# A change to a kernel

A Trainium2 kernel in Tile for eight cores. Each change is traced through the code before it is run; then its result is given, and at the end why.

## The inputs

From the reference program:

~~~python
kernel_name = 'mk_seq_preln_d1_jaxref_r4_55715e'
~~~

The reference program's inputs, by name, type and shape, before any split over the cores:

~~~text
L0_attn_x: bfloat16 [16, 512, 256]
L0_attn_ln0_w: bfloat16 [256]
L0_attn_ln0_b: bfloat16 [256]
L0_attn_ln1_w: bfloat16 [4, 256]
L0_attn_ln1_b: bfloat16 [4, 256]
L0_attn_ln2_w: bfloat16 [4, 256]
L0_attn_ln2_b: bfloat16 [4, 256]
L0_attn_time_decay: bfloat16 [4, 256]
L0_attn_time_first: bfloat16 [4, 256]
L0_attn_tmk: bfloat16 [4, 256]
L0_attn_tmv: bfloat16 [4, 256]
L0_attn_tmr: bfloat16 [4, 256]
L0_attn_Wk: bfloat16 [4, 256, 256]
L0_attn_Wv: bfloat16 [4, 256, 256]
L0_attn_Wr: bfloat16 [4, 256, 256]
L0_attn_Wo: bfloat16 [4, 256, 256]
L0_attn_cmk: bfloat16 [4, 256]
L0_attn_cmr: bfloat16 [4, 256]
L0_attn_Wck: bfloat16 [4, 1024, 256]
L0_attn_Wcv: bfloat16 [4, 256, 1024]
L0_attn_Wcr: bfloat16 [4, 256, 256]
L0_ffn_Wc: bfloat16 [256, 32, 4]
L0_ffn_bc: bfloat16 [32, 4]
L0_ffn_W1: bfloat16 [32, 4, 256, 32]
L0_ffn_b1: bfloat16 [32, 4, 32]
L0_ffn_W2: bfloat16 [32, 4, 256, 32]
L0_ffn_b2: bfloat16 [32, 4, 256]
~~~

## The kernel

This version passes the check below.

~~~python
from concourse import mybir
import concourse.bass as bass
F32 = mybir.dt.float32
BF = mybir.dt.bfloat16
F16 = mybir.dt.float16
A = mybir.AluOpType
AF = mybir.ActivationFunctionType
L, T, C, FF, NB = 4, 512, 256, 1024, 2
EPS = 1e-5
P0 = -12000.0
BIG = 1e30
LN16 = 2.772588722239781
RMIN = -36.0
def input_shard_spec():
    return {"L0_attn_x": (("core_a", "core_b", "hbm"), None, None)}
def kernel(tc, ins, outs):
    from contextlib import ExitStack
    with ExitStack() as st:
        _build(tc, ins, outs, st)
def _build(tc, ins, outs, st):
    nc = tc.nc
    v, g, s, pe = nc.vector, nc.gpsimd, nc.scalar, nc.tensor
    out = outs[0]
    ins = {k: a[tuple(slice(None) for _ in a.shape)] for k, a in ins.items()}
    out = out[:, :, :]
    X = {k[len("L0_attn_"):]: a for k, a in ins.items() if k.startswith("L0_attn_")}
    M = {k[len("L0_ffn_"):]: a for k, a in ins.items() if k.startswith("L0_ffn_")}
    cst = st.enter_context(tc.sbuf_pool(name="cst", bufs=1))
    wk = st.enter_context(tc.sbuf_pool(name="wk", bufs=2))
    psA = st.enter_context(tc.psum_pool(name="psA", bufs=4))
    psF = st.enter_context(tc.psum_pool(name="psF", bufs=4))
    def pa(dt=F32, name="pa"):
        return psA.tile([128, 512 if dt is F32 else 1024], dt, name=name, tag="pa")
    def pf(dt=F32, name="pf"):
        return psF.tile([128, 512 if dt is F32 else 1024], dt, name=name, tag="pf")
    s.preload_act_table_set("natural_log_exp_and_others")
    x0 = [cst.tile([128, 4, C], BF, name=f"x0_{b}") for b in range(NB)]
    for b in range(NB):
        nc.sync.dma_start(out=x0[b][:], in_=X["x"][b].rearrange("(i p) c -> p i c", p=128))
    lnw0 = cst.tile([128, C], BF, name="lnw0")
    lnb0 = cst.tile([128, C], BF, name="lnb0")
    nc.scalar.dma_start(out=lnw0[:], in_=X["ln0_w"].partition_broadcast(128))
    nc.scalar.dma_start(out=lnb0[:], in_=X["ln0_b"].partition_broadcast(128))
    PN = ["ln1_w", "ln1_b", "ln2_w", "ln2_b", "time_decay", "time_first", "tmk", "tmv", "tmr", "cmk", "cmr"]
    prow = cst.tile([44, C], BF, name="prow")
    for i, n in enumerate(PN):
        nc.scalar.dma_start(out=prow[4 * i:4 * i + 4, :], in_=X[n])
    WS = (("Wk", 256, 256), ("Wv", 256, 256), ("Wr", 256, 256), ("Wo", 256, 256), ("Wck", 1024, 256), ("Wcr", 256, 256),
          ("Wcv", 256, 1024))
    W = {}
    def load_layer(l):
        for n, rows, cols in WS:
            t = wk.tile([128, cols // 128, rows], BF, name="w" + n, tag="w" + n, bufs=2)
            W[n, l] = t
            nc.sync.dma_start_transpose(out=t[:], in_=X[n][l])
    def w_(n, l, kt, lo, hi):
        return W[n, l][:, kt, lo:hi]
    load_layer(0)
    load_layer(1)
    w1 = cst.tile([128, 2, 128, 32], BF, name="w1")
    for dh in range(2):
        nc.sync.dma_start(out=w1[:, dh], in_=M["W1"].rearrange("e s (p h) f -> h p (e s) f", h=2)[dh])
    w2 = wk.tile([128, 32, 8, 32], BF, name="w2", tag="w2", bufs=1)
    for e4 in range(4):
        nc.sync.dma_start(out=w2[32 * e4:32 * e4 + 32],
                          in_=M["W2"].rearrange("e s (p h) f -> s p e h f", h=8)[e4])
    w2t = cst.tile([128, 32, 256], BF, name="w2t")
    wc = cst.tile([128, 2, 128], BF, name="wc")
    nc.sync.dma_start(out=wc[:], in_=M["Wc"].rearrange("(h p) e s -> p h (e s)", p=128))
    b2n = cst.tile([128, 256], BF, name="b2n")
    nc.sync.dma_start(out=b2n[:], in_=M["b2"].rearrange("e s d -> (e s) d"))
    b2p = cst.tile([128, 8, 32], BF, name="b2p")
    g.tensor_copy(b2p[:], b2n[:].rearrange("p (q k) -> p k q", k=8))
    LB = cst.tile([3, 128], BF, name="LB")
    RT = cst.tile([3, 512], BF, name="RT")
    tief = cst.tile([1, 512], F32, name="tief")
    tieh = cst.tile([1, 512], BF, name="tieh")
    tiel = cst.tile([1, 512], BF, name="tiel")
    g.memset(LB[:], 1.0)
    nc.sync.dma_start(out=LB[0:1], in_=M["bc"].rearrange("e s -> (e s)").unsqueeze(0))
    g.iota(tief[:].rearrange("p (a b) -> p a b", b=32), pattern=[[0, 16], [1, 32]], base=0, channel_multiplier=0,
           allow_small_or_imprecise_dtypes=True)
    g.tensor_scalar(tief[:], tief[:], 1e-6 / 31.0, 0.0, A.mult, A.add)
    g.tensor_copy(tieh[:], tief[:])
    g.tensor_tensor(tiel[:], tief[:], tieh[:], A.subtract)
    g.memset(RT[:], 1.0)
    nc.sync.dma_start(out=RT[1:2], in_=tieh[:])
    nc.sync.dma_start(out=RT[2:3], in_=tiel[:])
    def ident(dt, val, name):
        t = cst.tile([128, 128], dt, name=name)
        g.memset(t[:], 0.0)
        g.affine_select(out=t[:], in_=t[:], compare_op=A.not_equal, fill=val, base=0, pattern=[[-1, 128]],
                        channel_multiplier=1)
        return t
    idb = ident(BF, 1.0, "idb")
    idp = ident(F16, 1.0, "idp")
    idn = ident(F16, -1.0, "idn")
    gm = cst.tile([128, 4], F32, name="gm")
    g.memset(gm[:], 1.0)
    g.affine_select(out=gm[:], in_=gm[:], compare_op=A.is_ge, fill=0.0, base=0, pattern=[[-32, 4]], channel_multiplier=1)
    g.affine_select(out=gm[:], in_=gm[:], compare_op=A.is_ge, fill=0.0, base=31, pattern=[[32, 4]], channel_multiplier=-1)
    ln16 = cst.tile([128, 1], F32, name="ln16")
    g.memset(ln16[:], LN16)
    one = cst.tile([128, 1], F32, name="one")
    g.memset(one[:], 1.0)
    nhalf = cst.tile([128, 8], F32, name="nhalf")
    g.memset(nhalf[:], -0.5)
    b1n = cst.tile([32, 128], BF, name="b1n")
    nc.sync.dma_start(out=b1n[:], in_=M["b1"].rearrange("e s f -> (e s f)").rearrange("(j q) -> j q", q=128))
    b1p = pf(BF)
    pe.transpose(b1p[:, 0:32], b1n[:], idb[0:32, 0:32])
    b1T = cst.tile([128, 32], F32, name="b1T")
    v.tensor_copy(b1T[:], b1p[:, 0:32])
    gneg = cst.tile([128, 4], F32, name="gneg")
    g.tensor_scalar(gneg[:], gm[:], BIG, -BIG, A.mult, A.add)
    B1X = cst.tile([128, 32, 4, 16], BF, name="B1X")
    for e in range(4):
        bq = cst.tile([128, 32], F32, name="bq", tag=f"bq{e}")
        g.tensor_scalar(bq[:], b1T[:], gm[:, e:e + 1], gneg[:, e:e + 1], A.mult, A.add)
        g.tensor_copy(B1X[:, :, e, :], bq[:].unsqueeze(2).to_broadcast([128, 32, 16]))
    pps = pf(BF)
    for ct in range(2):
        pe.transpose(pps[:, ct * 64:ct * 64 + 44], prow[:, ct * 128:ct * 128 + 128], idb[0:44, 0:44])
    prm = cst.tile([128, 2, 44], F32, name="prm")
    v.tensor_copy(prm[:], pps[:, 0:128].rearrange("p (a b) -> p a b", b=64)[:, :, 0:44])
    def par(n, l, ct):
        i = PN.index(n) * 4 + l
        return prm[:, ct, i:i + 1]
    prm2 = cst.tile([128, 2, 20], F32, name="prm2")
    v.tensor_scalar(prm2[:], prm[:, :, 24:44], -1.0, 1.0, A.mult, A.add)
    wdec = cst.tile([128, 2, 4], F32, name="wdec")
    s.activation(wdec[:], prm[:, :, 16:20], AF.Exp)
    v.tensor_scalar(wdec[:], wdec[:], -1.0, None, A.mult)
    def par1m(n, l, ct):
        i = (PN.index(n) - 6) * 4 + l
        return prm2[:, ct, i:i + 1]
    xr = [cst.tile([128, 4, C], F32, name=f"xr{b}") for b in range(NB)]
    hA = [cst.tile([128, 2, 513], F16, name=f"hA{b}") for b in range(NB)]
    hF = [cst.tile([128, 2, 513], F16, name=f"hF{b}") for b in range(NB)]
    ppT = [[cst.tile([128, 513], F16, name=f"pp{b}{o}") for o in range(2)] for b in range(NB)]
    aaT = [[cst.tile([128, 513], F16, name=f"aa{b}{o}") for o in range(2)] for b in range(NB)]
    bbT = [[cst.tile([128, 513], F16, name=f"bb{b}{o}") for o in range(2)] for b in range(NB)]
    for b in range(NB):
        g.memset(hA[b][:, :, 0:1], 0.0)
        g.memset(hF[b][:, :, 0:1], 0.0)
        for o in range(2):
            g.memset(ppT[b][o][:, 0:1], P0)
            g.memset(aaT[b][o][:, 0:1], 0.0)
            g.memset(bbT[b][o][:, 0:1], 0.0)
    def stats(src, b):
        st6 = wk.tile([128, 4, 6], F32, name="st6", tag=f"st6{b}")
        mv = wk.tile([128, 4, 2], F32, name="mv", tag=f"mv{b}")
        for i in range(4):
            v.bn_stats(st6[:, i, :], src[:, i, :])
            v.bn_aggr(mv[:, i, :], st6[:, i, :])
        ve = wk.tile([128, 4], F32, name="ve", tag=f"ve{b}")
        rs = wk.tile([128, 4], F32, name="rs", tag=f"rs{b}")
        g.tensor_scalar(ve[:], mv[:, :, 1], 1.0, EPS, A.mult, A.add)
        g.tensor_tensor(rs[:], ve[:], nhalf[:, 0:4], A.pow)
        return mv, rs
    def norm16(src, b):
        mv, rs = stats(src, b)
        z = wk.tile([128, 4, C], F16, name="z", tag=f"z{b}", bufs=1)
        for i in range(4):
            v.tensor_scalar(z[:, i, :], src[:, i, :], mv[:, i, 0:1], rs[:, i:i + 1], A.subtract, A.mult)
        return z
    def to_cm(z, pool):
        pz = pool(F16)
        pzv = pz[:].rearrange("p (c t) -> p c t", c=2)
        for ct in range(2):
            for i in range(4):
                pe.transpose(pzv[:, ct, i * 128:(i + 1) * 128], z[:, i, ct * 128:(ct + 1) * 128], idp[:])
        return pzv
    def ln_cm(src, b, h, wn, bn, l, pool):
        z = norm16(src, b)
        pz = to_cm(z, pool)
        for ct in range(2):
            s.activation(h[:, ct, 1:513], pz[:, ct, :], AF.Identity, scale=par(wn, l, ct), bias=par(bn, l, ct))
    def mix(h, b, n, l, tag):
        xk = wk.tile([128, 2, T], F16, name="xk", tag=f"xk{tag}{b}", bufs=1)
        for ct in range(2):
            ga = wk.tile([128, T], F16, name="ga", tag="ga")
            gb = wk.tile([128, T], F16, name="gb", tag="gb")
            g.tensor_scalar(ga[:], h[:, ct, 0:512], par1m(n, l, ct), 0.0, A.mult, A.add)
            v.tensor_scalar(gb[:], h[:, ct, 1:513], par(n, l, ct), None, A.mult)
            v.tensor_tensor(xk[:, ct, :], ga[:], gb[:], A.add)
        return xk
    def init(b):
        mv, rs = stats(x0[b], b)
        t1 = wk.tile([128, 4], F32, name="t1i", tag=f"t1i{b}")
        t2 = wk.tile([128, 4], F32, name="t2i", tag=f"t2i{b}")
        cb = wk.tile([128, 4], F32, name="cbi", tag=f"cbi{b}")
        g.tensor_tensor(t1[:], rs[:], rs[:], A.mult)
        g.tensor_tensor(t1[:], t1[:], mv[:, :, 1], A.mult)
        g.tensor_scalar(t1[:], t1[:], 1.0, EPS, A.mult, A.add)
        g.tensor_tensor(t2[:], t1[:], nhalf[:, 0:4], A.pow)
        g.tensor_tensor(cb[:], t2[:], rs[:], A.mult)
        y = wk.tile([128, 4, C], F32, name="yi", tag="yi", bufs=1)
        for i in range(4):
            v.tensor_scalar(y[:, i, :], x0[b][:, i, :], mv[:, i, 0:1], cb[:, i:i + 1], A.subtract, A.mult)
        v.tensor_tensor(y[:], y[:], lnw0[:].unsqueeze(1).to_broadcast([128, 4, C]), A.mult)
        v.tensor_tensor(xr[b][:], y[:], lnb0[:].unsqueeze(1).to_broadcast([128, 4, C]), A.add)
    def attn(b, l):
        h = hA[b]
        ln_cm(xr[b], b, h, "ln1_w", "ln1_b", l, pa)
        yield
        xk = mix(h, b, "tmk", l, "k")
        yield
        xv = mix(h, b, "tmv", l, "v")
        yield
        xrr = mix(h, b, "tmr", l, "r")
        rw = wk.tile([128, 2, T], F16, name="rw", tag=f"rw{b}", bufs=1)
        yield
        def proj(n, xx, ot):
            p = pa()
            for ct in range(2):
                pe.matmul(p[:], w_(n, l, ct, ot * 128, ot * 128 + 128), xx[:, ct, :], start=(ct == 0), stop=(ct == 1))
            return p
        for ot in range(2):
            pp, aa, bb = ppT[b][ot], aaT[b][ot], bbT[b][ot]
            wd = wdec[:, ot, l:l + 1]
            kp = proj("Wk", xk, ot)
            v.tensor_tensor_scan(pp[:, 1:513], wd.to_broadcast([128, 512]), kp[:], P0, A.add, A.max)
            yield
            pe.matmul(kp[:], idn[:], pp[:, 1:513], start=False, stop=True, skip_group_check=True)
            e2b = wk.tile([128, T], F16, name="e2b", tag=f"e2b{b}", bufs=1)
            s.activation(e2b[:], kp[:], AF.Exp)
            r1 = pa()
            pe.matmul(r1[:], idp[:], pp[:, 0:512], start=True, stop=False)
            pe.matmul(r1[:], idn[:], pp[:, 1:513], start=False, stop=True)
            e1b = wk.tile([128, T], F32, name="e1b", tag=f"e1b{b}", bufs=1)
            s.activation(e1b[:], r1[:], AF.Exp, bias=wd)
            vp = proj("Wv", xv, ot)
            v16 = wk.tile([128, T], F16, name="v16", tag=f"v16{b}", bufs=1)
            s.activation(v16[:], vp[:], AF.Copy)
            yield
            v.tensor_tensor_scan(bb[:, 1:512], e1b[:, 0:511], e2b[:, 0:511], 0.0, A.mult, A.add)
            e2v = wk.tile([128, T], F16, name="e2v", tag=f"e2v{b}", bufs=1)
            v.tensor_tensor(e2v[:], e2b[:], v16[:], A.mult)
            pe.matmul(kp[:], idp[:], pp[:, 1:513], start=False, stop=False, skip_group_check=True)
            pe.matmul(kp[:], idn[:], pp[:, 0:512], start=False, stop=True, skip_group_check=True)
            y16 = wk.tile([128, T], F16, name="y16", tag=f"t1{b}", bufs=1)
            v.tensor_scalar(y16[:], kp[:], par("time_first", l, ot), 0.0, A.add, A.max)
            pe.matmul(kp[:], idn[:], y16[:], start=False, stop=True, skip_group_check=True)
            E1 = wk.tile([128, T], F16, name="E1", tag=f"E1{b}", bufs=1)
            E2 = wk.tile([128, T], F16, name="E2", tag=f"E2{b}", bufs=1)
            s.activation(E1[:], y16[:], AF.Exp, scale=-1.0)
            s.activation(E2[:], kp[:], AF.Exp, bias=par("time_first", l, ot))
            yield
            v.tensor_tensor_scan(aa[:, 1:512], e1b[:, 0:511], e2v[:, 0:511], 0.0, A.mult, A.add)
            rp = proj("Wr", xrr, ot)
            er = wk.tile([128, T], F32, name="er", tag=f"er{b}", bufs=1)
            v.tensor_scalar(er[:], rp[:], RMIN, None, A.max)
            s.activation(er[:], er[:], AF.Exp, scale=-1.0)
            yield
            t3 = wk.tile([128, T], F16, name="t3", tag=f"t3{b}", bufs=1)
            v.tensor_tensor(t3[:], E1[:], bb[:, 0:512], A.mult)
            dn = pa()
            pe.matmul(dn[:], idp[:], t3[:], start=True, stop=False)
            pe.matmul(dn[:], idp[:], E2[:], start=False, stop=True)
            zz = wk.tile([128, T], F32, name="zz", tag=f"zz{b}", bufs=1)
            v.scalar_tensor_tensor(zz[:], er[:], 1.0, dn[:], A.add, A.mult)
            s.activation(zz[:], zz[:], AF.Ln)
            gg = wk.tile([128, T], F16, name="gg", tag=f"gg{b}", bufs=1)
            s.activation(gg[:], zz[:], AF.Exp, scale=-1.0)
            yield
            t1 = wk.tile([128, T], F16, name="t1", tag=f"t1{b}", bufs=1)
            t2 = wk.tile([128, T], F16, name="t2", tag=f"t2{b}", bufs=1)
            g.tensor_tensor(t2[:], E2[:], v16[:], A.mult)
            v.tensor_tensor(t1[:], E1[:], aa[:, 0:512], A.mult)
            v.tensor_tensor(t1[:], t1[:], t2[:], A.add)
            v.tensor_tensor(rw[:, ot, :], t1[:], gg[:], A.mult)
            yield
        for hh in range(2):
            po = pa()
            for ii in range(2):
                i = hh * 2 + ii
                for ot in range(2):
                    pe.matmul(po[:, ii * 256:ii * 256 + 256], rw[:, ot, i * 128:i * 128 + 128], w_("Wo", l, ot, 0, 256),
                              start=(ot == 0), stop=(ot == 1))
            xs = xr[b][:, 2 * hh:2 * hh + 2, :]
            v.tensor_tensor(xs, xs, po[:].rearrange("p (a c) -> p a c", a=2), A.add)
        yield
    def ffn(b, l):
        h = hF[b]
        ln_cm(xr[b], b, h, "ln2_w", "ln2_b", l, pf)
        yield
        xk = mix(h, b, "cmk", l, "k")
        yield
        xrr = mix(h, b, "cmr", l, "r")
        yield
        kf = wk.tile([128, 8, T], F16, name="kf", tag=f"kf{b}", bufs=1)
        for ft in range(8):
            p = pf()
            for ct in range(2):
                pe.matmul(p[:], w_("Wck", l, ct, ft * 128, ft * 128 + 128), xk[:, ct, :], start=(ct == 0), stop=(ct == 1))
            rl = wk.tile([128, T], F16, name="rl", tag="rl")
            s.activation(rl[:], p[:], AF.Relu, scale=0.25)
            (g if ft % 2 else v).tensor_tensor(kf[:, ft, :], rl[:], rl[:], A.mult)
            if ft % 2:
                yield
        sg = wk.tile([128, 4, C], F16, name="sg", tag=f"rw{b}", bufs=1)
        for hh in range(2):
            p = pf()
            for ii in range(2):
                i = hh * 2 + ii
                for ct in range(2):
                    pe.matmul(p[:, ii * 256:ii * 256 + 256], xrr[:, ct, i * 128:i * 128 + 128], w_("Wcr", l, ct, 0, 256),
                              start=(ct == 0), stop=(ct == 1))
            er = wk.tile([128, T], F32, name="erf", tag=f"er{b}", bufs=1)
            v.tensor_scalar(er[:], p[:], RMIN, None, A.max)
            s.activation(er[:], er[:], AF.Exp, scale=-1.0)
            s.activation(er[:], er[:], AF.Ln, bias=one[:])
            s.activation(sg[:, 2 * hh:2 * hh + 2, :].rearrange("p a c -> p (a c)"), er[:], AF.Exp, scale=-1.0, bias=ln16[:])
            yield
        for hh in range(2):
            p = pf()
            for ii in range(2):
                i = hh * 2 + ii
                for ft in range(8):
                    pe.matmul(p[:, ii * 256:ii * 256 + 256], kf[:, ft, i * 128:i * 128 + 128], w_("Wcv", l, ft, 0, 256),
                              start=(ft == 0), stop=(ft == 7))
            gt = wk.tile([128, 2, C], F32, name="gt", tag=f"zz{b}", bufs=1)
            v.tensor_tensor(gt[:], sg[:, 2 * hh:2 * hh + 2, :], p[:].rearrange("p (a c) -> p a c", a=2), A.mult)
            xs = xr[b][:, 2 * hh:2 * hh + 2, :]
            g.tensor_tensor(xs, xs, gt[:], A.add)
            yield
    def moe(b):
        x1 = xr[b]
        v.tensor_tensor(x1[:], x1[:], x0[b][:], A.add)
        n16 = norm16(x1, b)
        pz = to_cm(n16, pa)
        nT = wk.tile([128, 2, T], F16, name="nT", tag="xkk0", bufs=1)
        s.activation(nT[:], pz, AF.Copy)
        yield
        lg = pa()
        for ct in range(2):
            pe.matmul(lg[:], wc[:, ct, :], nT[:, ct, :], start=(ct == 0), stop=False)
        pe.matmul(lg[:], LB[:], RT[:], start=False, stop=True)
        mx = wk.tile([128, 16], F32, name="mx", tag="mx")
        lgv = lg[:].rearrange("p (n t) -> p n t", t=32)
        v.tensor_reduce(mx[:], lgv, mybir.AxisListType.X, A.max)
        pT = wk.tile([128, 16, 32], F16, name="pT", tag="xkv0", bufs=1)
        v.tensor_tensor(pT[:], lgv, mx[:].unsqueeze(2).to_broadcast([128, 16, 32]), A.is_equal)
        yield
        pq = pa(F16)
        for i in range(4):
            pe.transpose(pq[:, i * 128:i * 128 + 128], pT[:, 4 * i:4 * i + 4, :].rearrange("p a b -> p (a b)"), idp[:])
        bd = wk.tile([128, 4, 4, 128], F16, name="bd", tag="yi", bufs=1)
        for k in range(4):
            v.tensor_scalar(bd[:, :, k, :], pq[:, 0:512].rearrange("p (i e) -> p i e", i=4), gm[:, k:k + 1], None, A.mult)
        yield
        P16 = wk.tile([128, 2, 128, 16], F16, name="P16", tag=f"kf{b}", bufs=1)
        for i in range(4):
            for dh in range(2):
                p = pa()
                pe.matmul(p[:], n16[:, i, :].rearrange("p (m h) -> p h m", h=2)[:, dh, :],
                          bd[:, i].rearrange("p k e -> p (k e)"), start=True, stop=True)
                o = P16[:, dh, :, 4 * i:4 * i + 4].rearrange("p e k -> p k e")
                src = p[:].rearrange("p (k e) -> p k e", k=4)
                if dh:
                    s.activation(o, src, AF.Copy)
                else:
                    v.tensor_copy(o, src)
            yield
        inr = wk.tile([128, 32, 64], F16, name="inr", tag="yi", bufs=1)
        for jb in range(4):
            p = pa()
            pe.matmul(p[:], idb[:], B1X[:, jb * 8:jb * 8 + 8].rearrange("p j e n -> p (j e n)"), start=True, stop=False,
                      skip_group_check=True)
            for jj in range(8):
                j = jb * 8 + jj
                o = p[:, jj * 64:jj * 64 + 64]
                for dh in range(2):
                    pe.matmul(o, w1[:, dh, 4 * j:4 * j + 4, :].rearrange("p e f -> p (e f)"), P16[:, dh, 4 * j:4 * j + 4, :].rearrange("p e n -> p (e n)"),
                              start=False, stop=(dh == 1), skip_group_check=True)
            s.activation(inr[:, jb * 8:jb * 8 + 8, :].rearrange("p a b -> p (a b)"), p[:], AF.Relu)
            yield
        RT16 = wk.tile([128, 2, 128, 16], F16, name="RT16", tag="RT16", bufs=1)
        for jb in range(4):
            for dh in range(2):
                p = pa()
                for jj in range(8):
                    j = jb * 8 + jj
                    pe.matmul(p[:, jj * 64:jj * 64 + 64], w2t[:, j, dh * 128:dh * 128 + 128], inr[:, j, :],
                              start=True, stop=True)
                o = RT16[:, dh, jb * 32:jb * 32 + 32, :].rearrange("p a b -> p (a b)")
                if dh:
                    s.activation(o, p[:], AF.Copy)
                else:
                    v.tensor_copy(o, p[:])
            yield
        R16 = wk.tile([128, 16, 256], F16, name="R16", tag=f"kf{b}", bufs=1)
        for q in range(4):
            p = pa(F16)
            for n in range(4):
                for dh in range(2):
                    pe.transpose(p[:, n * 256 + dh * 128:n * 256 + dh * 128 + 128], RT16[:, dh, :, q * 4 + n], idp[:])
            o = R16[:, q * 4:q * 4 + 4, :].rearrange("p a b -> p (a b)")
            if q % 2:
                s.activation(o, p[:], AF.Copy)
            else:
                v.tensor_copy(o, p[:])
            yield
        mine = wk.tile([128, 4, C], BF, name="mine", tag=f"xkr{b}", bufs=1)
        for i in range(4):
            p = pa()
            po = p[:, 0:256]
            pe.matmul(po, pT[:, 4 * i:4 * i + 4, :].rearrange("p a b -> p (a b)"), b2p[:].rearrange("p a b -> p (a b)"),
                      start=True, stop=True, skip_group_check=True)
            for n in range(4):
                pe.matmul(p[32 * n:32 * n + 32, 0:256], pT[:, 4 * i + n, :], R16[:, 4 * i + n, :],
                          start=False, stop=True, skip_group_check=True, tile_position=(0, 32 * n))
            v.tensor_tensor(mine[:, i, :].rearrange("p (q k) -> p q k", k=8), x1[:, i, :].rearrange("p (q k) -> p q k", k=8),
                            po.rearrange("p (k q) -> p q k", k=8), A.add)
        yield
        every = wk.tile([128, 8, 1024], BF, name="every", tag="w2", bufs=1)
        with tc.collective(replica_groups=[list(range(8))], shared_outs=[every[:]], sems=1) as cc:
            (recv,) = cc.sems
            cc.remote_dma_broadcast_einops(every[:], mine[:].rearrange("p a c -> p (a c)"), remote_sem=recv,
                                           repeat="R p f -> S p R f")
            cc.wait_inc(recv, 16, acquire=[every[:]])
        for r in range(8):
            nc.sync.dma_start(out=out[2 * r + b].rearrange("(i p) c -> p i c", p=128),
                              in_=every[:, r, :].rearrange("p (i c) -> p i c", i=4))
        yield
    def prog(b):
        init(b)
        yield
        for l in range(L):
            yield from attn(b, l)
            yield from ffn(b, l)
            if b == 1 and l < 2:
                load_layer(l + 2)
        yield from moe(b)
    def w2prep():
        for q in range(4):
            v.transpose(w2t[:, q * 8:q * 8 + 8, :].rearrange("p a b -> p (a b)"),
                        w2[:, q * 8:q * 8 + 8].rearrange("p a b c -> p (a b c)"))
    pr = [prog(0), prog(1)]
    LAG = 17
    done = [False, False]
    step = 0
    while not all(done):
        for b in range(NB):
            if b == 1 and step < LAG:
                continue
            if not done[b]:
                try:
                    next(pr[b])
                except StopIteration:
                    done[b] = True
        step += 1
        if step == 60:
            w2prep()
~~~

## The check

Each version is built for the chip and then run in the instruction-level simulator with its race detector on. The run must end, and the outputs must be finite and agree with the reference within bounds. A version can fail by a data race, a semaphore race, a deadlock, NaN or inf, wrong values, a read of memory that it has not written, or a refusal by the build. The simulator fills memory that was never written with NaN and refuses most reads of bytes that still belong to an earlier tile. Tile gives a tile its slot at its first write; tiles of one tag take their slots in the order in which the code first writes them, while other ready work may be reordered; a deadlock over slots is found when the kernel is built.

## Change 1, to the kernel above

~~~diff
--- before.py
+++ after.py
@@ -35,57 +35,93 @@
         return psF.tile([128, 512 if dt is F32 else 1024], dt, name=name, tag="pf")
     s.preload_act_table_set("natural_log_exp_and_others")
     x0 = [cst.tile([128, 4, C], BF, name=f"x0_{b}") for b in range(NB)]
+    lnw0 = cst.tile([128, C], BF, name="lnw0")
+    lnb0 = cst.tile([128, C], BF, name="lnb0")
+    PN = ["ln1_w", "ln1_b", "ln2_w", "ln2_b", "time_decay", "time_first", "tmk", "tmv", "tmr", "cmk", "cmr"]
+    prow = cst.tile([44, C], BF, name="prow")
+    WS = {"Wk": (256, 256), "Wv": (256, 256), "Wr": (256, 256), "Wo": (256, 256), "Wck": (1024, 256),
+          "Wcr": (256, 256), "Wcv": (256, 1024)}
+    MIXN = {"Wk": "tmk", "Wv": "tmv", "Wr": "tmr", "Wcr": "cmr"}
+    W = {}
+    def load_w(n, l):
+        rows, cols = WS[n]
+        t = wk.tile([128, cols // 128, rows], BF, name="w" + n, tag="raw" if n in MIXN else "w" + n,
+                    bufs=4 if n in MIXN else 2)
+        W[n, l] = t
+        nc.sync.dma_start_transpose(out=t[:], in_=X[n][l])
     for b in range(NB):
         nc.sync.dma_start(out=x0[b][:], in_=X["x"][b].rearrange("(i p) c -> p i c", p=128))
-    lnw0 = cst.tile([128, C], BF, name="lnw0")
-    lnb0 = cst.tile([128, C], BF, name="lnb0")
-    nc.scalar.dma_start(out=lnw0[:], in_=X["ln0_w"].partition_broadcast(128))
-    nc.scalar.dma_start(out=lnb0[:], in_=X["ln0_b"].partition_broadcast(128))
-    PN = ["ln1_w", "ln1_b", "ln2_w", "ln2_b", "time_decay", "time_first", "tmk", "tmv", "tmr", "cmk", "cmr"]
-    prow = cst.tile([44, C], BF, name="prow")
-    for i, n in enumerate(PN):
-        nc.scalar.dma_start(out=prow[4 * i:4 * i + 4, :], in_=X[n])
-    WS = (("Wk", 256, 256), ("Wv", 256, 256), ("Wr", 256, 256), ("Wo", 256, 256), ("Wck", 1024, 256), ("Wcr", 256, 256),
-          ("Wcv", 256, 1024))
-    W = {}
-    def load_layer(l):
-        for n, rows, cols in WS:
-            t = wk.tile([128, cols // 128, rows], BF, name="w" + n, tag="w" + n, bufs=2)
-            W[n, l] = t
-            nc.sync.dma_start_transpose(out=t[:], in_=X[n][l])
+        if b == 0:
+            for i, n in enumerate(PN):
+                nc.scalar.dma_start(out=prow[4 * i:4 * i + 4, :], in_=X[n])
+            nc.scalar.dma_start(out=lnw0[:], in_=X["ln0_w"].partition_broadcast(128))
+            nc.scalar.dma_start(out=lnb0[:], in_=X["ln0_b"].partition_broadcast(128))
+            for n in ("Wk", "Wv", "Wr"):
+                load_w(n, 0)
+    for n in ("Wo", "Wcr", "Wck", "Wcv"):
+        load_w(n, 0)
     def w_(n, l, kt, lo, hi):
         return W[n, l][:, kt, lo:hi]
-    load_layer(0)
-    load_layer(1)
+    def fold(n, l, engs):
+        t = wk.tile([128, 2, 2, 256], F16, name="f" + n, tag="f" + n, bufs=2)
+        raw = W[n, l]
+        k = 0
+        for ab, pr_ in ((0, par), (1, par1m)):
+            for ct in range(2):
+                e = engs[k % len(engs)]
+                k += 1
+                sc = pr_(MIXN[n], l, ct)
+                if e is s:
+                    s.activation(t[:, ab, ct, :], raw[:, ct, :], AF.Copy, scale=sc)
+                else:
+                    e.tensor_scalar(t[:, ab, ct, :], raw[:, ct, :], sc, 0.0, A.mult, A.add)
+        W[n, l] = t
     w1 = cst.tile([128, 2, 128, 32], BF, name="w1")
-    for dh in range(2):
-        nc.sync.dma_start(out=w1[:, dh], in_=M["W1"].rearrange("e s (p h) f -> h p (e s) f", h=2)[dh])
-    w2 = wk.tile([128, 32, 8, 32], BF, name="w2", tag="w2", bufs=1)
-    for e4 in range(4):
-        nc.sync.dma_start(out=w2[32 * e4:32 * e4 + 32],
-                          in_=M["W2"].rearrange("e s (p h) f -> s p e h f", h=8)[e4])
     w2t = cst.tile([128, 32, 256], BF, name="w2t")
     wc = cst.tile([128, 2, 128], BF, name="wc")
-    nc.sync.dma_start(out=wc[:], in_=M["Wc"].rearrange("(h p) e s -> p h (e s)", p=128))
     b2n = cst.tile([128, 256], BF, name="b2n")
-    nc.sync.dma_start(out=b2n[:], in_=M["b2"].rearrange("e s d -> (e s) d"))
     b2p = cst.tile([128, 8, 32], BF, name="b2p")
-    g.tensor_copy(b2p[:], b2n[:].rearrange("p (q k) -> p k q", k=8))
     LB = cst.tile([3, 128], BF, name="LB")
     RT = cst.tile([3, 512], BF, name="RT")
-    tief = cst.tile([1, 512], F32, name="tief")
-    tieh = cst.tile([1, 512], BF, name="tieh")
-    tiel = cst.tile([1, 512], BF, name="tiel")
-    g.memset(LB[:], 1.0)
-    nc.sync.dma_start(out=LB[0:1], in_=M["bc"].rearrange("e s -> (e s)").unsqueeze(0))
-    g.iota(tief[:].rearrange("p (a b) -> p a b", b=32), pattern=[[0, 16], [1, 32]], base=0, channel_multiplier=0,
-           allow_small_or_imprecise_dtypes=True)
-    g.tensor_scalar(tief[:], tief[:], 1e-6 / 31.0, 0.0, A.mult, A.add)
-    g.tensor_copy(tieh[:], tief[:])
-    g.tensor_tensor(tiel[:], tief[:], tieh[:], A.subtract)
-    g.memset(RT[:], 1.0)
-    nc.sync.dma_start(out=RT[1:2], in_=tieh[:])
-    nc.sync.dma_start(out=RT[2:3], in_=tiel[:])
+    b1n = cst.tile([32, 128], BF, name="b1n")
+    b1T = cst.tile([128, 32], F32, name="b1T")
+    B1X = cst.tile([128, 32, 4, 16], BF, name="B1X")
+    def moe_loads():
+        for dh in range(2):
+            nc.sync.dma_start(out=w1[:, dh], in_=M["W1"].rearrange("e s (p h) f -> h p (e s) f", h=2)[dh])
+        nc.sync.dma_start(out=wc[:], in_=M["Wc"].rearrange("(h p) e s -> p h (e s)", p=128))
+        nc.sync.dma_start(out=b2n[:], in_=M["b2"].rearrange("e s d -> (e s) d"))
+        nc.sync.dma_start(out=b1n[:], in_=M["b1"].rearrange("e s f -> (e s f)").rearrange("(j q) -> j q", q=128))
+        g.tensor_copy(b2p[:], b2n[:].rearrange("p (q k) -> p k q", k=8))
+    def moe_w2(q):
+        w2 = wk.tile([128, 8, 8, 32], BF, name="w2", tag="yi", bufs=1)
+        for e4 in range(4):
+            nc.sync.dma_start(out=w2[32 * e4:32 * e4 + 32],
+                              in_=M["W2"][8 * q:8 * q + 8].rearrange("e s (p h) f -> s p e h f", h=8)[e4])
+        v.transpose(w2t[:, q * 8:q * 8 + 8, :].rearrange("p a b -> p (a b)"), w2[:].rearrange("p a b c -> p (a b c)"))
+    def moe_consts():
+        tief = wk.tile([1, 512], F32, name="tief", tag="yi", bufs=1)
+        tieh = cst.tile([1, 512], BF, name="tieh")
+        tiel = cst.tile([1, 512], BF, name="tiel")
+        g.memset(LB[:], 1.0)
+        nc.sync.dma_start(out=LB[0:1], in_=M["bc"].rearrange("e s -> (e s)").unsqueeze(0))
+        g.iota(tief[:].rearrange("p (a b) -> p a b", b=32), pattern=[[0, 16], [1, 32]], base=0, channel_multiplier=0,
+               allow_small_or_imprecise_dtypes=True)
+        g.tensor_scalar(tief[:], tief[:], 1e-6 / 31.0, 0.0, A.mult, A.add)
+        g.tensor_copy(tieh[:], tief[:])
+        g.tensor_tensor(tiel[:], tief[:], tieh[:], A.subtract)
+        g.memset(RT[:], 1.0)
+        nc.sync.dma_start(out=RT[1:2], in_=tieh[:])
+        nc.sync.dma_start(out=RT[2:3], in_=tiel[:])
+        b1p = pf(BF)
+        pe.transpose(b1p[:, 0:32], b1n[:], idb[0:32, 0:32])
+        v.tensor_copy(b1T[:], b1p[:, 0:32])
+        gneg = cst.tile([128, 4], F32, name="gneg")
+        g.tensor_scalar(gneg[:], gm[:], BIG, -BIG, A.mult, A.add)
+        for e in range(4):
+            bq = cst.tile([128, 32], F32, name="bq", tag=f"bq{e}")
+            g.tensor_scalar(bq[:], b1T[:], gm[:, e:e + 1], gneg[:, e:e + 1], A.mult, A.add)
+            g.tensor_copy(B1X[:, :, e, :], bq[:].unsqueeze(2).to_broadcast([128, 32, 16]))
     def ident(dt, val, name):
         t = cst.tile([128, 128], dt, name=name)
         g.memset(t[:], 0.0)
@@ -103,21 +139,10 @@
     g.memset(ln16[:], LN16)
     one = cst.tile([128, 1], F32, name="one")
     g.memset(one[:], 1.0)
-    nhalf = cst.tile([128, 8], F32, name="nhalf")
-    g.memset(nhalf[:], -0.5)
-    b1n = cst.tile([32, 128], BF, name="b1n")
-    nc.sync.dma_start(out=b1n[:], in_=M["b1"].rearrange("e s f -> (e s f)").rearrange("(j q) -> j q", q=128))
-    b1p = pf(BF)
-    pe.transpose(b1p[:, 0:32], b1n[:], idb[0:32, 0:32])
-    b1T = cst.tile([128, 32], F32, name="b1T")
-    v.tensor_copy(b1T[:], b1p[:, 0:32])
-    gneg = cst.tile([128, 4], F32, name="gneg")
-    g.tensor_scalar(gneg[:], gm[:], BIG, -BIG, A.mult, A.add)
-    B1X = cst.tile([128, 32, 4, 16], BF, name="B1X")
-    for e in range(4):
-        bq = cst.tile([128, 32], F32, name="bq", tag=f"bq{e}")
-        g.tensor_scalar(bq[:], b1T[:], gm[:, e:e + 1], gneg[:, e:e + 1], A.mult, A.add)
-        g.tensor_copy(B1X[:, :, e, :], bq[:].unsqueeze(2).to_broadcast([128, 32, 16]))
+    epsc = cst.tile([128, 1], F32, name="epsc")
+    g.memset(epsc[:], EPS)
+    rmn = cst.tile([128, 1], F32, name="rmn")
+    g.memset(rmn[:], -RMIN)
     pps = pf(BF)
     for ct in range(2):
         pe.transpose(pps[:, ct * 64:ct * 64 + 44], prow[:, ct * 128:ct * 128 + 128], idb[0:44, 0:44])
@@ -153,10 +178,9 @@
         for i in range(4):
             v.bn_stats(st6[:, i, :], src[:, i, :])
             v.bn_aggr(mv[:, i, :], st6[:, i, :])
-        ve = wk.tile([128, 4], F32, name="ve", tag=f"ve{b}")
         rs = wk.tile([128, 4], F32, name="rs", tag=f"rs{b}")
-        g.tensor_scalar(ve[:], mv[:, :, 1], 1.0, EPS, A.mult, A.add)
-        g.tensor_tensor(rs[:], ve[:], nhalf[:, 0:4], A.pow)
+        s.activation(rs[:], mv[:, :, 1], AF.Ln, bias=epsc[:])
+        s.activation(rs[:], rs[:], AF.Exp, scale=-0.5)
         return mv, rs
     def norm16(src, b):
         mv, rs = stats(src, b)
@@ -192,8 +216,8 @@
         cb = wk.tile([128, 4], F32, name="cbi", tag=f"cbi{b}")
         g.tensor_tensor(t1[:], rs[:], rs[:], A.mult)
         g.tensor_tensor(t1[:], t1[:], mv[:, :, 1], A.mult)
-        g.tensor_scalar(t1[:], t1[:], 1.0, EPS, A.mult, A.add)
-        g.tensor_tensor(t2[:], t1[:], nhalf[:, 0:4], A.pow)
+        s.activation(t1[:], t1[:], AF.Ln, bias=epsc[:])
+        s.activation(t2[:], t1[:], AF.Exp, scale=-0.5)
         g.tensor_tensor(cb[:], t2[:], rs[:], A.mult)
         y = wk.tile([128, 4, C], F32, name="yi", tag="yi", bufs=1)
         for i in range(4):
@@ -204,68 +228,66 @@
         h = hA[b]
         ln_cm(xr[b], b, h, "ln1_w", "ln1_b", l, pa)
         yield
-        xk = mix(h, b, "tmk", l, "k")
-        yield
-        xv = mix(h, b, "tmv", l, "v")
-        yield
-        xrr = mix(h, b, "tmr", l, "r")
         rw = wk.tile([128, 2, T], F16, name="rw", tag=f"rw{b}", bufs=1)
         yield
-        def proj(n, xx, ot):
+        def proj(n, ot):
             p = pa()
-            for ct in range(2):
-                pe.matmul(p[:], w_(n, l, ct, ot * 128, ot * 128 + 128), xx[:, ct, :], start=(ct == 0), stop=(ct == 1))
+            f = W[n, l]
+            for ab in range(2):
+                for ct in range(2):
+                    pe.matmul(p[:], f[:, ab, ct, ot * 128:ot * 128 + 128], h[:, ct, 1 - ab:513 - ab],
+                              start=(ab + ct == 0), stop=(ab + ct == 2))
             return p
         for ot in range(2):
             pp, aa, bb = ppT[b][ot], aaT[b][ot], bbT[b][ot]
             wd = wdec[:, ot, l:l + 1]
-            kp = proj("Wk", xk, ot)
+            kp = proj("Wk", ot)
             v.tensor_tensor_scan(pp[:, 1:513], wd.to_broadcast([128, 512]), kp[:], P0, A.add, A.max)
             yield
             pe.matmul(kp[:], idn[:], pp[:, 1:513], start=False, stop=True, skip_group_check=True)
-            e2b = wk.tile([128, T], F16, name="e2b", tag=f"e2b{b}", bufs=1)
+            e2b = wk.tile([128, T], F16, name="e2b", tag=f"e2b{b}", bufs=2)
             s.activation(e2b[:], kp[:], AF.Exp)
             r1 = pa()
             pe.matmul(r1[:], idp[:], pp[:, 0:512], start=True, stop=False)
             pe.matmul(r1[:], idn[:], pp[:, 1:513], start=False, stop=True)
-            e1b = wk.tile([128, T], F32, name="e1b", tag=f"e1b{b}", bufs=1)
+            e1b = wk.tile([128, T], F32, name="e1b", tag=f"e1b{b}", bufs=2)
             s.activation(e1b[:], r1[:], AF.Exp, bias=wd)
-            vp = proj("Wv", xv, ot)
-            v16 = wk.tile([128, T], F16, name="v16", tag=f"v16{b}", bufs=1)
+            vp = proj("Wv", ot)
+            v16 = wk.tile([128, T], F16, name="v16", tag=f"v16{b}", bufs=2)
             s.activation(v16[:], vp[:], AF.Copy)
             yield
             v.tensor_tensor_scan(bb[:, 1:512], e1b[:, 0:511], e2b[:, 0:511], 0.0, A.mult, A.add)
-            e2v = wk.tile([128, T], F16, name="e2v", tag=f"e2v{b}", bufs=1)
+            e2v = wk.tile([128, T], F16, name="e2v", tag=f"e2v{b}", bufs=2)
             v.tensor_tensor(e2v[:], e2b[:], v16[:], A.mult)
             pe.matmul(kp[:], idp[:], pp[:, 1:513], start=False, stop=False, skip_group_check=True)
             pe.matmul(kp[:], idn[:], pp[:, 0:512], start=False, stop=True, skip_group_check=True)
-            y16 = wk.tile([128, T], F16, name="y16", tag=f"t1{b}", bufs=1)
-            v.tensor_scalar(y16[:], kp[:], par("time_first", l, ot), 0.0, A.add, A.max)
+            y16 = wk.tile([128, T], F16, name="y16", tag=f"t1{b}", bufs=2)
+            s.activation(y16[:], kp[:], AF.Relu, bias=par("time_first", l, ot))
             pe.matmul(kp[:], idn[:], y16[:], start=False, stop=True, skip_group_check=True)
-            E1 = wk.tile([128, T], F16, name="E1", tag=f"E1{b}", bufs=1)
-            E2 = wk.tile([128, T], F16, name="E2", tag=f"E2{b}", bufs=1)
+            E1 = wk.tile([128, T], F16, name="E1", tag=f"E1{b}", bufs=2)
+            E2 = wk.tile([128, T], F16, name="E2", tag=f"E2{b}", bufs=2)
             s.activation(E1[:], y16[:], AF.Exp, scale=-1.0)
             s.activation(E2[:], kp[:], AF.Exp, bias=par("time_first", l, ot))
             yield
             v.tensor_tensor_scan(aa[:, 1:512], e1b[:, 0:511], e2v[:, 0:511], 0.0, A.mult, A.add)
-            rp = proj("Wr", xrr, ot)
-            er = wk.tile([128, T], F32, name="er", tag=f"er{b}", bufs=1)
-            v.tensor_scalar(er[:], rp[:], RMIN, None, A.max)
-            s.activation(er[:], er[:], AF.Exp, scale=-1.0)
-            yield
-            t3 = wk.tile([128, T], F16, name="t3", tag=f"t3{b}", bufs=1)
+            rp = proj("Wr", ot)
+            er = wk.tile([128, T], F32, name="er", tag=f"er{b}", bufs=2)
+            s.activation(er[:], rp[:], AF.Relu, bias=rmn[:])
+            s.activation(er[:], er[:], AF.Exp, scale=-1.0, bias=rmn[:])
+            yield
+            t3 = wk.tile([128, T], F16, name="t3", tag=f"e2b{b}", bufs=2)
             v.tensor_tensor(t3[:], E1[:], bb[:, 0:512], A.mult)
             dn = pa()
             pe.matmul(dn[:], idp[:], t3[:], start=True, stop=False)
             pe.matmul(dn[:], idp[:], E2[:], start=False, stop=True)
-            zz = wk.tile([128, T], F32, name="zz", tag=f"zz{b}", bufs=1)
+            zz = er
             v.scalar_tensor_tensor(zz[:], er[:], 1.0, dn[:], A.add, A.mult)
             s.activation(zz[:], zz[:], AF.Ln)
-            gg = wk.tile([128, T], F16, name="gg", tag=f"gg{b}", bufs=1)
+            gg = wk.tile([128, T], F16, name="gg", tag=f"t1{b}", bufs=2)
             s.activation(gg[:], zz[:], AF.Exp, scale=-1.0)
             yield
-            t1 = wk.tile([128, T], F16, name="t1", tag=f"t1{b}", bufs=1)
-            t2 = wk.tile([128, T], F16, name="t2", tag=f"t2{b}", bufs=1)
+            t1 = E1
+            t2 = wk.tile([128, T], F16, name="t2", tag=f"t2{b}", bufs=2)
             g.tensor_tensor(t2[:], E2[:], v16[:], A.mult)
             v.tensor_tensor(t1[:], E1[:], aa[:, 0:512], A.mult)
             v.tensor_tensor(t1[:], t1[:], t2[:], A.add)
@@ -281,13 +303,11 @@
             xs = xr[b][:, 2 * hh:2 * hh + 2, :]
             v.tensor_tensor(xs, xs, po[:].rearrange("p (a c) -> p a c", a=2), A.add)
         yield
-    def ffn(b, l):
+    def ffn(b, l, folds):
         h = hF[b]
         ln_cm(xr[b], b, h, "ln2_w", "ln2_b", l, pf)
         yield
         xk = mix(h, b, "cmk", l, "k")
-        yield
-        xrr = mix(h, b, "cmr", l, "r")
         yield
         kf = wk.tile([128, 8, T], F16, name="kf", tag=f"kf{b}", bufs=1)
         for ft in range(8):
@@ -296,20 +316,24 @@
                 pe.matmul(p[:], w_("Wck", l, ct, ft * 128, ft * 128 + 128), xk[:, ct, :], start=(ct == 0), stop=(ct == 1))
             rl = wk.tile([128, T], F16, name="rl", tag="rl")
             s.activation(rl[:], p[:], AF.Relu, scale=0.25)
-            (g if ft % 2 else v).tensor_tensor(kf[:, ft, :], rl[:], rl[:], A.mult)
+            (v if ft in (0, 3, 6) else g).tensor_tensor(kf[:, ft, :], rl[:], rl[:], A.mult)
             if ft % 2:
+                if folds:
+                    fold(("Wk", "Wv", "Wr", "Wcr")[ft // 2], l + 1, (g,))
                 yield
         sg = wk.tile([128, 4, C], F16, name="sg", tag=f"rw{b}", bufs=1)
         for hh in range(2):
             p = pf()
             for ii in range(2):
                 i = hh * 2 + ii
-                for ct in range(2):
-                    pe.matmul(p[:, ii * 256:ii * 256 + 256], xrr[:, ct, i * 128:i * 128 + 128], w_("Wcr", l, ct, 0, 256),
-                              start=(ct == 0), stop=(ct == 1))
-            er = wk.tile([128, T], F32, name="erf", tag=f"er{b}", bufs=1)
-            v.tensor_scalar(er[:], p[:], RMIN, None, A.max)
-            s.activation(er[:], er[:], AF.Exp, scale=-1.0)
+                f = W["Wcr", l]
+                for ab in range(2):
+                    for ct in range(2):
+                        pe.matmul(p[:, ii * 256:ii * 256 + 256], h[:, ct, i * 128 + 1 - ab:i * 128 + 129 - ab],
+                                  f[:, ab, ct, :], start=(ab + ct == 0), stop=(ab + ct == 2))
+            er = wk.tile([128, T], F32, name="erf", tag=f"er{b}", bufs=2)
+            s.activation(er[:], p[:], AF.Relu, bias=rmn[:])
+            s.activation(er[:], er[:], AF.Exp, scale=-1.0, bias=rmn[:])
             s.activation(er[:], er[:], AF.Ln, bias=one[:])
             s.activation(sg[:, 2 * hh:2 * hh + 2, :].rearrange("p a c -> p (a c)"), er[:], AF.Exp, scale=-1.0, bias=ln16[:])
             yield
@@ -320,7 +344,7 @@
                 for ft in range(8):
                     pe.matmul(p[:, ii * 256:ii * 256 + 256], kf[:, ft, i * 128:i * 128 + 128], w_("Wcv", l, ft, 0, 256),
                               start=(ft == 0), stop=(ft == 7))
-            gt = wk.tile([128, 2, C], F32, name="gt", tag=f"zz{b}", bufs=1)
+            gt = wk.tile([128, 2, C], F32, name="gt", tag=f"e1b{b}", bufs=2)
             v.tensor_tensor(gt[:], sg[:, 2 * hh:2 * hh + 2, :], p[:].rearrange("p (a c) -> p a c", a=2), A.mult)
             xs = xr[b][:, 2 * hh:2 * hh + 2, :]
             g.tensor_tensor(xs, xs, gt[:], A.add)
@@ -330,7 +354,7 @@
         v.tensor_tensor(x1[:], x1[:], x0[b][:], A.add)
         n16 = norm16(x1, b)
         pz = to_cm(n16, pa)
-        nT = wk.tile([128, 2, T], F16, name="nT", tag="xkk0", bufs=1)
+        nT = wk.tile([128, 2, T], F16, name="nT", tag=f"xkk{b}", bufs=1)
         s.activation(nT[:], pz, AF.Copy)
         yield
         lg = pa()
@@ -340,7 +364,7 @@
         mx = wk.tile([128, 16], F32, name="mx", tag="mx")
         lgv = lg[:].rearrange("p (n t) -> p n t", t=32)
         v.tensor_reduce(mx[:], lgv, mybir.AxisListType.X, A.max)
-        pT = wk.tile([128, 16, 32], F16, name="pT", tag="xkv0", bufs=1)
+        pT = wk.tile([128, 16, 32], F16, name="pT", tag=f"pT", bufs=1)
         v.tensor_tensor(pT[:], lgv, mx[:].unsqueeze(2).to_broadcast([128, 16, 32]), A.is_equal)
         yield
         pq = pa(F16)
@@ -402,43 +426,54 @@
             else:
                 v.tensor_copy(o, p[:])
             yield
-        mine = wk.tile([128, 4, C], BF, name="mine", tag=f"xkr{b}", bufs=1)
-        for i in range(4):
-            p = pa()
-            po = p[:, 0:256]
-            pe.matmul(po, pT[:, 4 * i:4 * i + 4, :].rearrange("p a b -> p (a b)"), b2p[:].rearrange("p a b -> p (a b)"),
-                      start=True, stop=True, skip_group_check=True)
-            for n in range(4):
-                pe.matmul(p[32 * n:32 * n + 32, 0:256], pT[:, 4 * i + n, :], R16[:, 4 * i + n, :],
-                          start=False, stop=True, skip_group_check=True, tile_position=(0, 32 * n))
-            v.tensor_tensor(mine[:, i, :].rearrange("p (q k) -> p q k", k=8), x1[:, i, :].rearrange("p (q k) -> p q k", k=8),
-                            po.rearrange("p (k q) -> p q k", k=8), A.add)
-        yield
-        every = wk.tile([128, 8, 1024], BF, name="every", tag="w2", bufs=1)
-        with tc.collective(replica_groups=[list(range(8))], shared_outs=[every[:]], sems=1) as cc:
-            (recv,) = cc.sems
-            cc.remote_dma_broadcast_einops(every[:], mine[:].rearrange("p a c -> p (a c)"), remote_sem=recv,
-                                           repeat="R p f -> S p R f")
-            cc.wait_inc(recv, 16, acquire=[every[:]])
-        for r in range(8):
-            nc.sync.dma_start(out=out[2 * r + b].rearrange("(i p) c -> p i c", p=128),
-                              in_=every[:, r, :].rearrange("p (i c) -> p i c", i=4))
+        mine = wk.tile([128, 4, C], BF, name="mine", tag=f"xkk{b}", bufs=1)
+        every = [wk.tile([128, 8, C], BF, name="every", tag="wWck" if i % 2 else "wWcv", bufs=2) for i in range(4)]
+        with tc.collective(replica_groups=[list(range(8))], shared_outs=[e_[:] for e_ in every], sems=4) as cc:
+            for i in range(4):
+                p = pa()
+                po = p[:, 0:256]
+                pe.matmul(po, pT[:, 4 * i:4 * i + 4, :].rearrange("p a b -> p (a b)"),
+                          b2p[:].rearrange("p a b -> p (a b)"), start=True, stop=True, skip_group_check=True)
+                for n in range(4):
+                    pe.matmul(p[32 * n:32 * n + 32, 0:256], pT[:, 4 * i + n, :], R16[:, 4 * i + n, :],
+                              start=False, stop=True, skip_group_check=True, tile_position=(0, 32 * n))
+                v.tensor_tensor(mine[:, i, :].rearrange("p (q k) -> p q k", k=8),
+                                x1[:, i, :].rearrange("p (q k) -> p q k", k=8),
+                                po.rearrange("p (k q) -> p q k", k=8), A.add)
+                cc.remote_dma_broadcast_einops(every[i][:], mine[:, i, :], remote_sem=cc.sems[i],
+                                               repeat="R p f -> S p R f")
+            for i in range(4):
+                cc.wait_inc(cc.sems[i], 16, acquire=[every[i][:]])
+        for i in range(4):
+            nc.sync.dma_start(out=out.rearrange("(r b) (i p) c -> b i p r c", b=2, p=128)[b, i], in_=every[i][:])
         yield
     def prog(b):
         init(b)
         yield
         for l in range(L):
             yield from attn(b, l)
-            yield from ffn(b, l)
+            if b == 0 and l + 1 < L:
+                for n in ("Wk", "Wv", "Wr", "Wcr"):
+                    load_w(n, l + 1)
+                for n in ("Wo", "Wck", "Wcv"):
+                    load_w(n, l + 1)
+            yield
+            if b == 0 and l == 0:
+                moe_loads()
             if b == 1 and l < 2:
-                load_layer(l + 2)
+                moe_w2(2 * l)
+            yield from ffn(b, l, b == 0 and l + 1 < L)
+            if b == 1 and l < 2:
+                moe_w2(2 * l + 1)
+            if b == 1 and l == 2:
+                moe_consts()
         yield from moe(b)
-    def w2prep():
-        for q in range(4):
-            v.transpose(w2t[:, q * 8:q * 8 + 8, :].rearrange("p a b -> p (a b)"),
-                        w2[:, q * 8:q * 8 + 8].rearrange("p a b c -> p (a b c)"))
+    fold("Wk", 0, (v, g, s))
+    fold("Wv", 0, (g, v, s))
+    fold("Wr", 0, (g,))
+    fold("Wcr", 0, (g,))
     pr = [prog(0), prog(1)]
-    LAG = 17
+    LAG = 12
     done = [False, False]
     step = 0
     while not all(done):
@@ -451,5 +486,3 @@
                 except StopIteration:
                     done[b] = True
         step += 1
-        if step == 60:
-            w2prep()
~~~

### Trace

1. Hunks in order.
- Setup: weights load through `load_w`. Four go to tag `raw` (bufs=4) and are folded into F16 tiles `f`+n (bufs=2). MoE loads move into `moe_loads`, `moe_w2` and `moe_consts`; `w2` and `tief` use tag `yi`.
- Constants: `epsc` and `rmn` are new, `nhalf` goes.
- `stats` and `init`: Ln/Exp replace pow.
- `attn`: three mixes and two of their yields go, `proj` reads `h` shifted, several tags get bufs=2, and `t3`, `gg`, `zz`, `t1` reuse other tags or tiles.
- `ffn`: Wcr is folded, folds for l+1 are emitted, and the `xrr` mix and its yield go.
- `moe`: `nT` and `mine` use `xkk{b}`, `pT` uses tag `pT` bufs=1 for both batches, and `every` becomes four tiles on `wWck`/`wWcv` with four semaphores.
- `prog`: an extra yield after attn. LAG goes from 17 to 12.

2. Does SBUF still fit? In `cst`, per partition and padded to 32 B: x0 4096, lnw0/lnb0 1024, prow 512, w1 16384, w2t 16384, wc/b2n/b2p 1536, LB 256, RT 1024, b1n 256, b1T 128, B1X 4096, tieh/tiel 2048, gneg and bq 544, identities 768, five small constants 160, prm/prm2/wdec 544, xr 8192, hA/hF 8320, the scan tiles 12672. Sum 78944.
In `wk`: raw 4096, wWo 2048, wWck 8192, wWcv 8192, folds 16384, statistics 640, z 4096, xkk 4096, ga/gb 4096, init smalls 384, yi 4096, rw 4096, the doubled attention tags 45056, kf 16384, rl 2048, mx 128, pT 1024, RT16 8192. Sum 133248.
The total is 212192 B. The Trainium skill's SBUF page gives about 208 KiB usable. It fits by about 600 B.

3. Is the folded arithmetic the same? `xk = h_prev*(1-m) + h_cur*m` enters a contraction over channels, so scaling weight rows per channel is equivalent. In `proj`, ab=0 reads `h[:, ct, 1:513]` with the `par` fold and ab=1 reads `0:512` with `par1m`. `start` is true only at (0,0) and `stop` only at (1,1), so it is one group. For Wcr, i=0, ab=1 the slice is 0:128, the previous token. The weights have channels on partitions, so the `[128,1]` scalar scales the right axis. Equivalent.

4. Do the Relu clamps agree? `rmn` holds +36; exp(-relu(x+36)+36) = exp(-max(x,-36)). `y16 = Relu(kp + time_first)` equals the former add and max. `t1 = E1` is overwritten after `t3` has read E1. The later `gg` takes a `t1{b}` slot, with two slots for `y16` and `gg`. Nothing disagrees.

5. Can the fold slots block? `raw` has four slots and layer 0 fills them. The four loads of l+1 need the four layer-0 folds, which read only raw tiles and parameters. Folded l+1 takes the second slot of each `f` tag; l+2 needs batch 1's layer-l readers. Those are already behind in code and depend on nothing later. Closed by the 12-step lag against a 26-step layer.

6. The yield counts decide the moe overlap. `init` gives 1. `attn` gives 2 + 2*6 + 1 = 15. The added yield gives 1. `ffn` gives 1 + 1 + 4 + 2 + 2 = 10. A layer is therefore 26 calls and four layers end at call 105.
The `moe` calls are: 106 `nT`; 107 `pT`; 108 `pq`, `bd`; 109-112 P16; 113-116 inr; 117-120 RT16; 121-124 R16; 125 `mine` and the collective.
Batch 0 makes call k at step k-1; batch 1 makes call k at step k+11.

7. Does `every` wait on a weight that batch 1 still reads? `every[3]` takes the slot of `Wck` layer 3. Batch 0 writes it in call 125, step 124. Batch 1 ended ffn(3) by call 105, step 116, so those readers are earlier in code. Each `every` is 8*256*2 = 4096 B, the same as the weight tile. This suspicion goes away.

8. Now `pT`, with one slot for both batches: `pT = wk.tile([128, 16, 32], F16, name="pT", tag=f"pT", bufs=1)`. Batch 0 writes it at step 106 and reads it last in `pe.matmul(p[32 * n:32 * n + 32, 0:256], pT[:, 4 * i + n, :], R16[...])` at call 125, step 124. Batch 1 writes its `pT` at call 107, step 118. That write cannot get the slot until batch 0's matmuls of step 124 have read the old tile. By itself this is only a delay. The question is whether step 124 needs anything that comes after batch 1's `pT`.

9. The `pa` tag, four slots, in code order from step 118:
- step 118: batch 0 RT16 tiles, then batch 1 `lg`, which stays occupied because the `is_equal` that reads it writes the blocked `pT`.
- step 119: batch 0's last RT16 tiles, then batch 1 `pq = pa(F16)`, whose first write is `pe.transpose(pq[...], pT[...])` of batch 1's `pT`.
- steps 120-123: batch 0 R16, `p = pa(F16)` for q = 0..3.
- step 124: batch 0 `mine` tiles.

Tiles of one tag are first written in code order, so R16's q=0 tile cannot be first written before `pq` of batch 1. The cycle is: `pq`(1) needs `pT`(1); `pT`(1) needs the release of `pT`(0); that needs the `mine` matmuls of batch 0; these read R16(0); R16(0) is copied from `pa` tiles placed after `pq`(1). Reordering other ready work cannot break it, since every edge is a data dependency, a slot release or the first-write order of a tag.

10. Was that cycle present before? The old `pT` also shared one slot, tag `xkv0`. There a layer had 17 + 11 = 28 calls, so moe began at call 114, `pT` was call 115 and `mine` call 133. With LAG 17 batch 1's `pT` fell at step 131, and batch 0's `mine` at step 132 came before batch 1's `pq` in that same step. Only `lg`(1) stood in `pa`, leaving three slots for `mine`. So the shorter lag, with the collective at the same place in moe, is what puts `pq`(1) ahead of R16(0).

11. Other shared tags: `yi` holds inr(0) until step 119 and bd(1) is written after it in that step; RT16(1) is first written at step 128, after R16(0). For the collective, each of four semaphores is waited at 16 with its own acquire; builder internals are not printed.

12. Weighing: the arithmetic and space checks close, though space is tight. The slot cycle between `pT` and `pa` is independent of timing and would be met when the kernel is built, before any simulated value. The forecast is a deadlock over slots.

Verdict before the run: it deadlocks (chance of passing: 4 in 100).

### Result

The version deadlocked.

~~~text
concourse.bass_interp.DeadlockException: Deadlock detected!
Tile pT_3202 (needed by I-3203, InstTensorTensor from kernel.py::368) is waiting for a slot of tag 'pT' (without tag= or offset=, a tile's tag is its name) of pool 'wk' (bufs=1); all of that tag's slots are held by pT_2833.
If the tiles on a line above must be live at the same time, raise bufs= for their tag or give some of them another tag.
Core 0, ins I-3225, InstMatmult from kernel.py::372 deadlocked waiting for instruction I-3203, InstTensorTensor from kernel.py::368 to complete in instruction I-3225
Core 0, ins I-3226, InstMatmult from kernel.py::372 deadlocked waiting for instruction I-3203, InstTensorTensor from kernel.py::368 to complete in instruction I-3226
Core 0, ins I-3226, InstMatmult from kernel.py::372 deadlocked waiting for instruction I-3225, InstMatmult from kernel.py::372 to start in instruction I-3226
Core 0, ins I-3227, InstMatmult from kernel.py::372 deadlocked waiting for instruction I-3225, InstMatmult from kernel.py::372 to start in instruction I-3227
Core 0, ins I-3228, InstMatmult from kernel.py::372 deadlocked waiting for instruction I-3226, I
~~~

## Trying a fix

Steps 8 and 9 found this fault: pT_3202 is batch 1's tile, pT_2833 batch 0's, and kernel.py::372 is the transpose behind it. The message is cut. Giving each batch its own slot breaks this cycle. Tag `t2{b}` has equal 1024 B tiles, idle during moe(b); `bufs=2` on `pT` would exceed step 2's spare of about 600 B.

~~~diff
--- before.py
+++ after.py
@@ -365,5 +365,5 @@
         lgv = lg[:].rearrange("p (n t) -> p n t", t=32)
         v.tensor_reduce(mx[:], lgv, mybir.AxisListType.X, A.max)
-        pT = wk.tile([128, 16, 32], F16, name="pT", tag=f"pT", bufs=1)
+        pT = wk.tile([128, 16, 32], F16, name="pT", tag=f"t2{b}", bufs=2)
         v.tensor_tensor(pT[:], lgv, mx[:].unsqueeze(2).to_broadcast([128, 16, 32]), A.is_equal)
         yield
~~~

Batch 1's `pT` now waits only for attention reads earlier in code, so `pq` and the later `pa` tiles can proceed. By step 2's count the space falls by 1024 B to 211168 B. Of the other shared tags, `yi`, `RT16` and the weight tags under `every` release before their next first write in code order. What remains open is what the deadlock hid: the collective with four semaphores, and the numbers of the folded weights. Chance of passing: 77 in 100.

The patched version passed the check.

The run confirms that, with `pT` on `t2{b}`, the slot deadlock is gone and that the collective and the folded weights pass the check; the patched version was not run on a chip. The patch cures the fault for the check: neither batch's `pT` waits on the other's. It takes back no part of the change. The tag `t1{b}`, with tiles of equal size, would be another place, untried.

## Why change 1 failed

The rule that decides the case is given with the check: tiles of one tag are first written in the order in which the code writes them. So a tile that waits for a slot also holds back, in every tag where a tile's first write waits for its data, the tiles placed after that tile.

The passing kernel shared one slot too, under the tag `xkv0`. `LAG = 17` protected it: batch 0's `mine`, at step 132, preceded batch 1's `pq` within that step.

On a chip. The build stops while the instructions are being ordered, so no program exists and nothing reaches a chip.

The trace in hindsight. The forecast was right, for the right cause. Step 9 decided it, on the step numbers of step 6, which recount correctly: 26 calls a layer, `pT` at call 107, `mine` at call 125.

One clause of step 10 is false: the collective is not at the same place in `moe`. It had a call of its own after `mine` (call 134, the 21st of `moe`) and now shares the call of `mine` (call 125, the 20th). What kept its place is `mine`, the 20th call in both, so the conclusion about the shorter lag stands.

The space sum of step 2 is borne out only so far as neither run reported a refusal for space, and the patched version takes 1024 bytes less. The collective, whose builder internals step 11 left open, passed the check in the patched version. No second fault showed.

To carry over. When a change alters how the code of two generators interleaves, recount, for every tag that both use and whose slots can all be held, whether the read that frees a slot needs a tile of another shared tag placed after a tile whose first write waits, directly or through its data, for that slot.
